# A change to a kernel

A Trainium2 kernel in raw Bass. Each change is traced through the code before it is run; then its result is given, and at the end why.

## The inputs

From the reference program:

~~~python
kernel_name = 'mk_conv_seq_d2_conv_nhwc128_r4_c4fa64'
~~~

The reference program's inputs, by name, type and shape:

~~~text
x: float32 [1, 64, 64, 32]
L0_conv_tm_ln_in_w: float32 [2, 32]
L0_conv_tm_ln_in_b: float32 [2, 32]
L0_conv_tm_ap_w: float32 [2, 32, 32]
L0_conv_tm_ap_b: float32 [2, 32]
L0_conv_tm_ag_w: float32 [2, 32, 32]
L0_conv_tm_ag_b: float32 [2, 32]
L0_conv_tm_bp_w: float32 [2, 32, 32]
L0_conv_tm_bp_b: float32 [2, 32]
L0_conv_tm_bg_w: float32 [2, 32, 32]
L0_conv_tm_bg_b: float32 [2, 32]
L0_conv_tm_g_w: float32 [2, 32, 32]
L0_conv_tm_g_b: float32 [2, 32]
L0_conv_tm_lnout_w: float32 [2, 32]
L0_conv_tm_lnout_b: float32 [2, 32]
L0_conv_tm_zo_w: float32 [2, 32, 32]
L0_conv_tm_zo_b: float32 [2, 32]
L0_conv_ta_ln_w: float32 [2, 32]
L0_conv_ta_ln_b: float32 [2, 32]
L0_conv_ta_q_w: float32 [2, 32, 128]
L0_conv_ta_k_w: float32 [2, 32, 128]
L0_conv_ta_v_w: float32 [2, 32, 128]
L0_conv_ta_b_w: float32 [2, 32, 4]
L0_conv_ta_g_w: float32 [2, 32, 128]
L0_conv_ta_g_b: float32 [2, 128]
L0_conv_ta_o_w: float32 [2, 128, 32]
L0_conv_ta_o_b: float32 [2, 32]
L0_conv_pt_ln_w: float32 [32]
L0_conv_pt_ln_b: float32 [32]
L0_conv_pt_1_w: float32 [32, 128]
L0_conv_pt_1_b: float32 [128]
L0_conv_pt_2_w: float32 [128, 32]
L0_conv_pt_2_b: float32 [32]
L1_conv_w1: float32 [32, 8]
L1_conv_b1: float32 [8]
L1_conv_gamma: float32 [8]
L1_conv_beta: float32 [8]
L1_conv_mean: float32 [8]
L1_conv_var: float32 [8]
L1_conv_w2: float32 [8, 200]
L1_conv_b2: float32 [200]
~~~

## The kernel

This version passes the check below. Parts that the changes do not touch are left out, as marked.

~~~python
from contextlib import ExitStack
import concourse.bass as bass
from concourse import mybir
ALU = mybir.AluOpType
ACT = mybir.ActivationFunctionType
F32 = mybir.dt.float32
F32R = mybir.dt.float32r
AX_X = mybir.AxisListType.X
N = 64
C = 32
GB = 128 // C
RB = N // GB
F = RB * N
HALF = F // 2
HB = RB // 2
H = 4
CH = C // 2
TAPS = 25
KS = 5
PAD = KS // 2
G8 = 8
PW = N + 2 * PAD
PH = RB + 2 * PAD
VEC = {}
# ... lines 25 to 34 left out
NVEC = VEC["b2"] + TAPS
TAW = 2 * 128 + GB * H + C
CONST = ("center", "mean", "ident", "bdscale", "pair")
def build_program(nc, z_rows, z_cols, vecs, consts, selrow, tm_w, tm_rows, ta_w, ta_qk, pt_w, inv_w1, inv_w2, out):
    with ExitStack() as ctx:
        def sb(name, cols, dt=F32, parts=128):
            return ctx.enter_context(nc.sbuf_tensor(name, [parts, cols], dt))
        signals = {}
        NORMS = ("tm0_ln", "tm0_lng", "tm0_lno", "tm1_ln", "tm1_lno", "ta0_ln")
        RAISES = {"abproj": 8, "abtanh": 8, "ab": 8, "t": 4, "tB_act": 1, "tB_dve": 1, "bhi": 1, "braw": 32, "bias_hop": 16,
# ... lines 45 to 47 left out
        def shared(name):
            for norm in NORMS:
                if name == norm + "_xn":
                    return "ln_xn", 2 * [n for n in NORMS if n not in LN_BIAS_FOLDED].index(norm)
                if name.startswith(norm + "_"):
                    return "ln_" + name[len(norm) + 1:], 2 * NORMS.index(norm)
            if name[:4] == "tail" and name[5] == "_":
                return "tail" + name[5:], 3 * int(name[4])
            for kind in ("tm", "ta"):
                if name[:2] == kind and name[2] in "01" and name[3] == "_":
                    return kind + name[3:], int(name[2]) * RAISES.get(name[4:], 2)
            return name, 0
        def sig(name):
            name = shared(name)[0]
            if name not in signals:
                signals[name] = ctx.enter_context(nc.semaphore(name))
            return signals[name]
        def at(name, count):
            return shared(name)[1] + count
        psum = ctx.enter_context(nc.psum_tensor("psum", [128, 8 * HALF], F32))
# ... lines 68 to 77 left out
        def V(name):
            return vec[:, VEC[name]:VEC[name] + 1]
        def K(name):
            i = CONST.index(name)
            return cst[:, 128 * i:128 * i + 128]
# ... lines 83 to 94 left out
        Y = sb("Y", H * F)
# ... lines 96 to 106 left out
        NE = 4
        soft = sb("soft", 8 * HALF)
        E_ = [soft[:, i * HALF:(i + 1) * HALF] for i in range(NE)]
        PN = [soft[:, i * HALF:(i + 1) * HALF] for i in (4, 5)]
        PT = [soft[:, i * HALF:(i + 1) * HALF] for i in (6, 7)]
# ... lines 112 to 115 left out
        gate = sb("gate", F)
        gateR = sb("gateR", F)
        th = sb("th", F)
        xg = gateR
        abth = soft[:, 4 * HALF:5 * HALF]
        tP = og[0:64, 0:2 * F]
        tB = og[:, 2 * F:3 * F]
        upd = og[:, 3 * F:4 * F]
        brow = y[0:16, :]
        avout = [y[:, i * 256:(i + 1) * 256] for i in range(2)]
        z1T = sb("z1T", F)
        z1R = sb("z1R", F)
        z2R = sb("z2R", F)
        z2T, z4T, z3T = z0R, z0T, z1R
        perm = [vals[:, 0:F], vals[:, F:2 * F], gate]
        arrive = [vals[:, 2 * F:3 * F], vals[:, 3 * F:4 * F], z1T]
        qk = soft[0:32, 0:2 * 2 * H * 128]
        rowraw = gate[:, 0:4 * C]
        rowhi = th[:, 0:4 * C].bitcast(F32R)
        ivw2raw = gth[:, 0:TAPS * 128]
        w2raw = Y[:, 0:2 * KS * 128]
        w2hi = Y[:, 2 * KS * 128:4 * KS * 128].bitcast(F32R)
        hid = [og[:, i * HALF:(i + 1) * HALF] for i in range(8)]
        xpad = soft[:, 0:RB * PW]
        xs = abv[:, 0:(N + 2 * PAD) * PW]
        zr = x
        zhi = gateR[:, :].bitcast(F32R)
        zst = sb("zst", F, F32R)
        NPROD = 16
        prod = [room[:, i * F:(i + 1) * F] for room in (gth, lnroom, og) for i in range(4)] + [y, z1T, z1R, z2R]
        kbuf = [gate, th]
        res = Y[:, 0:F]
        hop = [nc.dram_tensor(f"hop{i}", (128, F), F32, kind="Internal").ap() for i in range(3)]
        xhop = nc.dram_tensor("xhop", (128, RB * PW), F32, kind="Internal").ap()
        bias_hop = [nc.dram_tensor(f"bias_hop{i}", (GB * H, F), F32, kind="Internal").ap() for i in range(2)]
        def half(buf, ch):
            return buf[:, ch * HALF:(ch + 1) * HALF]
        def raw_cols(ap):
            return ap.rearrange("p (n r g) -> p n g r", n=HB, g=GB)
        def sorted_cols(ap):
            return ap.rearrange("p (n g r) -> p n g r", n=HB, g=GB)
        xpad_v = xpad[:, :].rearrange("p (a b) -> p a b", b=PW)
        xs_v = xs.rearrange("p (a b) -> p a b", b=PW)
        def window(ch):
            return xpad_v[:, HB * ch:HB * ch + HB, PAD:PAD + N]
        def rows8(ap):
            return ap.rearrange("p (a b) -> p a b", b=N)
        AB_BANKS = ((4, 5, 6, 7), (0, 1, 2, 3))
        T_ORDER = (0, 2, 1, 3)
        def unit_parts(b):
            return bank[b].rearrange("p (r a k) -> p r a k", a=2, k=C)
        TILES = 16
        LAG_T, LAG_A, LAG_G, LAG_OUT = 3, 4, 5, 6
        QUADS = 4
        def tile_of(t):
            return t // GB, t % GB
        YBANKS = ((2, 3, 6, 7), (2, 3, 6, 7))
        VBANKS = ((0, 1, 4, 5), (0, 1, 4, 5))
        GBANKS = ((2, 3, 6, 7), (4, 5, 6, 7))
        T_BANK, OUT_BANK, AV_BANK = 4, 5, 6
        def value_block(m, g, i2):
            return ((m // 2) * GB + g) * HALF + ((m % 2) * 2 + i2) * 128
        def av_pairs():
            return psum[:, AV_BANK * HALF:(AV_BANK + 2) * HALF].rearrange("p (a f) -> p a f", a=2)[:, :, 0:128].rearrange(
                "p a (i q) -> p a i q", i=2)
        def og_tile(swap, u):
            m, g = tile_of(u)
            part = og[:, 1024 * m:1024 * (m + 1)]
            if swap:
                return part.rearrange("p (q g i a) -> p g i a q", g=GB, i=2, a=2)[:, g]
            return part.rearrange("p (g i a q) -> p g i a q", g=GB, i=2, a=2)[:, g]
        def gate_tile(u):
            m, g = tile_of(u)
            return gth[:, g * F + 4 * m * N:g * F + 4 * (m + 1) * N].rearrange("p (i a q) -> p i a q", i=2, a=2)
        def rows_of(buf, m):
            return buf[:, 4 * m * N:4 * (m + 1) * N]
        def cols_of(buf, m):
            return buf.rearrange("p (n r) -> p n r", r=RB)[:, :, 4 * m:4 * m + 4]
        SHIFTS = (-2, -1, 1, 2)
        UNITS = [("B", i, None) for i in range(KS)] + [("A", i, g) for i in range(KS) for g in range(GB)]
        ON_POOL = (1, 5, 8, 10, 13, 16, 20, 22)
        ON_DVE = [u for u in range(len(UNITS)) if u not in ON_POOL]
        ACCUMULATE = [[0], [2], [3], [4]] + [[KS + GB * i + g for g in range(GB)] for i in range(KS)]
        ACC_AFTER = {5: ((1, 0), (1, 1)), 6: ((2, 0),), 7: ((3, 0),), 9: ((0, 0),), 11: ((0, 1),), 14: ((2, 1), (4, 0)),
                     17: ((3, 1), (4, 1)), 19: ((5, 0),), 20: ((5, 1),), 23: ((6, 0), (6, 1)), 24: ((7, 0), (7, 1), (8, 0), (8, 1))}
        SECOND_HALVES = [n for accs in ACC_AFTER.values() for n, ch in accs if ch == 1]
        def acc_of(unit):
            return SECOND_HALVES.index([(0 if unit == 1 else unit) in units for units in ACCUMULATE].index(True)) + 1
        def half_rows(ch):
            return slice(ch * HB * PW, (ch + 1) * HB * PW)
        def product_window(u):
            kind, i, g = UNITS[u]
            if kind == "B":
                return xpad_v[:, :, i:i + N]
            return xs_v[:, PAD + RB * g:PAD + RB * g + RB, i:i + N]
        def product_bias(u):
            kind, i, g = UNITS[u]
            if kind == "B":
                return vec[:, VEC["b2"] + KS * i + PAD:VEC["b2"] + KS * i + PAD + 1]
            return b2shift[:, i:i + 1]
        HIDDEN_BANKS = (0, 1, 3, 4, 2, 5, 6, 7)
        SECOND_BANKS = (4, 3)
        def hid_bank(n):
            return bank[HIDDEN_BANKS[n]]
        def kern_banks(i):
            return psum[:, (2 + 2 * (i % 3)) * HALF:(4 + 2 * (i % 3)) * HALF]
        WARM_START, WARM_LN, WARM_WEIGHTS = 3, 5, 2
        WARM_TRIANGLE, WARM_KERNEL = 2, 4
        LN = {
            "tm0_ln": (z0R, x, 0, (0, 1), (2, 3), "tm0_lnin", "eps5"),
            "tm0_lng": (z0T, xg, 1, (4, 5), (6, 7), "tm0_lnin", "eps5"),
            "tm0_lno": (tB, y, 0, (2, 3), (6, 7), "tm0_lnout", "eps5x16"),
            "tm1_ln": (upd, x, 0, (0, 1), (2, 3), "tm1_lnin", "eps5"),
            "tm1_lno": (tB, y, 0, (2, 3), (6, 7), "tm1_lnout", "eps5x16"),
            "ta0_ln": (upd, x, 0, (0, 1), (2, 3), "ta0_ln", "eps5"),
        }
        LN_OF_SUM = ("tm1_ln", "ta0_ln")
        LN_BIAS_FOLDED = ("tm0_lno", "tm1_lno")
        TAIL = ((z3T, "ta1_ln", True), (z4T, "pt", False))
        TAIL_QUARTERS = ((0, 2), (2, 3), (3, 4))
        TAIL_CENTRE, TAIL_VAR = (0, 2, 6), (1, 3, 7)
        def tail_room(buf, k):
            m0, m1 = TAIL_QUARTERS[k]
            return buf[:, 256 * m0:256 * m1]
        def tail_bank(b, k):
            m0, m1 = TAIL_QUARTERS[k]
            return bank[b][:, 0:256 * (m1 - m0)]
        def by_positions(ap, k):
            m0, m1 = TAIL_QUARTERS[k]
            return ap.rearrange("p (n r) -> p n r", r=4 * (m1 - m0))
        def tail_positions(buf, s, k):
            m0, m1 = TAIL_QUARTERS[k]
            if TAIL[s][2]:
                return buf.rearrange("p (n r) -> p n r", r=RB)[:, :, 4 * m0:4 * m1]
            return by_positions(buf[:, 256 * m0:256 * m1], k)
        block = ctx.enter_context(nc.Block())
        @block.sync
        def _(sp):
            for ch in range(2):
                sp.dma_start(half(z0R, ch), z_rows[:, ch * HALF:(ch + 1) * HALF]).then_inc(sig(f"in_z0R_{ch}"), 16)
            sp.dma_start(tmw[:, 0:768], tm_w[:, 0:768]).then_inc(sig("in_tmw"), 16)
            sp.dma_start(z0T[:, :], z_cols).then_inc(sig("in_z0T"), 16)
            sp.wait_ge(sig("in_tmw"), at("in_tmw", 16))
            sp.dma_start(cst[:, 256:], consts[:, 256:]).then_inc(sig("in_const"), 16)
            sp.dma_start(tmw[:, 768:], tm_w[:, 768:]).then_inc(sig("in_tmw1"), 16)
            sp.dma_start(ptw[:, :], pt_w).then_inc(sig("in_ptw"), 16)
            sp.wait_ge(sig("tm0_ab"), at("tm0_ab", 8))
            sp.dma_start(taw[:, :], ta_w).then_inc(sig("in_taw"), 16)
            sp.dma_start(ivw1[:, :], inv_w1).then_inc(sig("in_ivw1"), 16)
            sp.dma_start(qk[:, :], ta_qk).then_inc(sig("in_qk"), 16)
            sp.dma_start(ivw2raw, inv_w2).then_inc(sig("in_ivw2"), 16)
            def relayout(i, name):
                sp.wait_ge(sig(f"{name}_permuted"), at(f"{name}_permuted", 1))
                sp.dma_start(hop[i][:, :], perm[i][:, :]).then_inc(sig(f"{name}_hop"), 16)
                sp.wait_ge(sig(f"{name}_hop"), at(f"{name}_hop", 16))
                for g in range(GB):
                    sp.dma_start(arrive[i][g * C:(g + 1) * C, :].rearrange("c (s f) -> c s f", s=GB),
                                 hop[i][:, g * RB * RB:(g + 1) * RB * RB].rearrange("(s c) f -> c s f", s=GB),
                                 ).then_inc(sig(f"{name}_arrived"), 16)
            relayout(0, "z1")
            relayout(1, "gate1")
            relayout(2, "z2")
            def attention(st, s):
                sp.wait_ge(sig(f"{st}_brow"), at(f"{st}_brow", 2))
                sp.dma_start(bias_hop[s][:, :], brow).then_inc(sig(f"{st}_bias_hop"), 16)
                sp.wait_ge(sig(f"{st}_bias_hop"), at(f"{st}_bias_hop", 16))
                for part in range(2):
                    sp.dma_start(braw[part * N:(part + 1) * N, :].rearrange("q (h k) -> q h k", h=H),
                                 bias_hop[s].rearrange("(h g) (r k) -> (g r) h k", h=H, k=N)).then_inc(sig(f"{st}_braw"), 16)
            attention("ta0", 0)
            attention("ta1", 1)
            sp.wait_ge(sig("xs_zero"), at("xs_zero", 2))
            sp.wait_ge(sig("pt_z"), at("pt_z", 1))
            sp.dma_start(xhop[:, half_rows(0)], xpad[:, half_rows(0)]).then_inc(sig("xhop0"), 16)
            for ch in range(2):
                sp.wait_ge(sig(f"xhop{ch}"), at(f"xhop{ch}", 16))
                for t in range(GB):
                    to = (PAD - SHIFTS[t]) * PW
                    sp.dma_start(xs[C * t:C * t + C, to:to + N * PW].rearrange("c (g f) -> c g f", g=GB)[:, :, half_rows(ch)],
                                 xhop.rearrange("(g c) f -> c g f", c=C)[:, :, half_rows(ch)]).then_inc(sig("xs"), 16)
            sp.wait_ge(sig("inv_result0"), at("inv_result0", 1))
            sp.dma_start(out[:, 0:HALF], half(res, 0)).then_inc(sig("stored"), 16)
            sp.wait_ge(sig("stored"), at("stored", 32))
        @block.gpsimd
        def _(pool):
            pool.memset(selraw[:, :], 0.0).then_inc(sig("sel_zero"), 1)
            pool.memset(rowraw, 0.0).then_inc(sig("sel_zero"), 1)
            pool.wait_ge(sig("sel_zero"), at("sel_zero", 2))
            for ch in range(2):
                pool.dma_start(selraw[2 * ch:2 * ch + 2, N * ch:N * ch + N], selrow[:, 0:N]).then_inc(sig("in_rows"), 16)
                for s in range(2):
                    pool.dma_start(rowraw[2 * ch:2 * ch + 2, 2 * C * s:2 * C * s + 2 * C].rearrange("p (a k) -> p a k", k=C),
                                   tm_rows[:, 512 * s:512 * s + 4 * C].rearrange("p (a h k) -> p a h k", h=2, k=C)[:, :, ch]).then_inc(sig("in_rows"), 16)
            def permute(i, name, src, ready):
                pool.wait_ge(sig(ready), at(ready, 2))
                pool.tensor_copy(perm[i][:, :].rearrange("p (g n r) -> p r g n", g=GB, n=RB),
                                 src[:, :].rearrange("p (r g n) -> p r g n", g=GB, n=RB)).then_inc(sig(f"{name}_permuted"), 1)
            def settle(i, name, dst, is_gate=False):
                pool.wait_ge(sig(f"{name}_arrived"), at(f"{name}_arrived", 16 * GB))
                src = arrive[i][:, :].rearrange("p (s r n) -> p r s n", s=GB, n=RB)
                dst = dst[:, :].rearrange("p (r s n) -> p r s n", s=GB, n=RB)
                if is_gate:
                    op = pool.tensor_scalar(dst, src, 0.5, 0.5, ALU.mult, ALU.add)
                else:
                    op = pool.tensor_copy(dst, src)
                op.then_inc(sig(f"{name}_settled"), 1)
            permute(0, "z1", z1T, "tm0_z")
            pool.wait_ge(sig("tm0_lng_x"), at("tm0_lng_x", 2))
            pool.wait_ge(sig("in_ivw2"), at("in_ivw2", 16))
            pool.wait_ge(sig("z1_permuted"), at("z1_permuted", 1))
            for g in range(GB):
                raw = ivw2raw.rearrange("p (i d q) -> p i d q", d=KS, q=128)[C * g:C * g + C, :, :, C * g:C * g + C]
                stacked = w2raw[C * g:C * g + C, 0:KS * 128].rearrange("p (i t m) -> p i t m", t=GB, m=C)
                for t, d in ((0, 0), (2, 3)):
                    if g + t > 0:
                        pool.wait_ge(sig("w2_raw"), 2 * g + t // 2)
                    pool.tensor_copy(stacked[:, :, t:t + 2, :], raw[:, :, d:d + 2, :]).then_inc(sig("w2_raw"), 1)
            pool.wait_ge(sig("w2_raw"), 2 * GB)
            pool.tensor_copy(w2raw[:, KS * 128:].rearrange("p (i q) -> p i q", q=128),
                             ivw2raw.rearrange("p (i d q) -> p i d q", d=KS, q=128)[:, :, PAD, :]).then_inc(sig("w2_raw"), 1)
            pool.wait_ge(sig("in_vec"), at("in_vec", 16))
            pool.wait_ge(sig("w2_raw"), 2 * GB + 1)
            for t in range(GB):
                if t > 0:
                    pool.wait_ge(sig("b2shift"), t)
                pool.tensor_copy(b2shift[C * t:C * t + C, :],
                                 vec[C * t:C * t + C, VEC["b2"]:VEC["b2"] + TAPS].rearrange("p (i d) -> p i d", d=KS)[:, :, SHIFTS[t] + PAD],
                                 ).then_inc(sig("b2shift"), 1)
            pool.wait_ge(sig("b2shift"), GB)
            permute(1, "gate1", th, "tm1_gtanh")
            settle(0, "z1", z1R)
            settle(1, "gate1", gateR, is_gate=True)
            def attention(st, swap):
                def opened(ch):
                    for g in range(GB):
                        pool.wait_ge(sig(f"{st}_g_act"), at(f"{st}_g_act", GB * ch + g + 1))
                        part = gth[:, g * F + ch * HALF:g * F + (ch + 1) * HALF]
                        pool.tensor_scalar(part, part, 1.0, 1.0, ALU.mult, ALU.add).then_inc(sig(f"{st}_opened"), 1)
                opened(0)
                for t in range(1, TILES + LAG_G):
                    if t <= TILES:
                        u = t - 1
                        pool.wait_ge(sig(f"{st}_rinv"), at(f"{st}_rinv", u + 1))
                        if u >= 2:
                            pool.wait_ge(sig(f"{st}_ptrans"), at(f"{st}_ptrans", u - 1))
                        pool.tensor_tensor(
                            PN[u % 2][:, :].rearrange("p (a k) -> p a k", k=N),
                            E_[u % NE][:, :].rearrange("p (a k) -> p a k", k=N),
                            rinv[:, 8 * u:8 * u + 8].unsqueeze(2).broadcast_to([128, 8, N]), ALU.mult,
                        ).then_inc(sig(f"{st}_probs"), 1)
                    if t == 4:
                        opened(1)
                    if t >= LAG_G and (t - LAG_G) % 2 == 0:
                        u = t - LAG_G
                        m, g = tile_of(u)
                        pool.wait_ge(sig(f"{st}_opened"), at(f"{st}_opened", GB * (m // 2) + g + 1))
                        pool.wait_ge(sig(f"{st}_avout"), at(f"{st}_avout", u // 2 + 1))
                        pool.tensor_tensor(og_tile(swap, u).rearrange("p i a q -> p (i a) q"), gate_tile(u).rearrange("p i a q -> p (i a) q"),
                                           avout[u // 2 % 2].rearrange("p (r q) -> p r q", q=N), ALU.mult).then_inc(sig(f"{st}_og_pool"), 1)
            permute(2, "z2", z2R, "tm1_z")
            settle(2, "z2", z2T)
            attention("ta0", True)
            attention("ta1", False)
            pool.wait_ge(sig("ta1_probs"), at("ta1_probs", TILES))
            pool.wait_ge(sig("ta1_ptrans"), at("ta1_ptrans", TILES))
            pool.memset(xpad[:, :], 0.0).then_inc(sig("xpad_zero"), 1)
            pool.wait_ge(sig("ta1_av"), at("ta1_av", TILES))
            for r0 in (PAD, N):
                pool.memset(xs[:, r0 * PW:(r0 + PAD) * PW], 0.0).then_inc(sig("xs_zero"), 1)
            pool.wait_ge(sig("pt_z"), at("pt_z", 2))
            for n, u in enumerate(ON_POOL):
                pool.wait_ge(sig("inv_kbuf"), n + 1)
                kind, i, g = UNITS[u]
                if kind == "A":
                    pool.wait_ge(sig("xs"), at("xs", 32 * GB))
                if u >= NPROD:
                    pool.wait_ge(sig("inv_acc"), acc_of(u - NPROD))
                pool.tensor_tensor(rows8(prod[u % NPROD]), rows8(kbuf[n % 2][:, :]), product_window(u), ALU.mult).then_inc(sig("inv_prod_pool"), 1)
                if n == 0:
                    pool.wait_ge(sig("inv_prod_dve"), 1)
                    pool.wait_ge(sig("inv_prod_pool"), 1)
                    pool.tensor_tensor(prod[0], prod[0], prod[1], ALU.add).then_inc(sig("inv_sum"), 1)
        @block.scalar
        def _(act):
            def squares(name):
                src, dst, sset, cb, vb, w, eps = LN[name]
                for ch in range(2):
                    act.wait_ge(sig(f"{name}_centered"), at(f"{name}_centered", ch + 1))
                    nc.scalar.activation(half(sq[sset], ch), bank[cb[ch]][:, :], ACT.Square).then_inc(sig(f"{name}_sq"), 1)
            def log_variance(name, ch):
                src, dst, sset, cb, vb, w, eps = LN[name]
                act.wait_ge(sig(f"{name}_var"), at(f"{name}_var", ch + 1))
                nc.scalar.activation(half(logv[sset], ch), bank[vb[ch]][:, :], ACT.Ln, bias=V(eps)).then_inc(sig(f"{name}_logv"), 1)
            def inverse_deviation(name, ch):
                sset = LN[name][2]
                act.wait_ge(sig(f"{name}_logv"), at(f"{name}_logv", ch + 1))
                nc.scalar.activation(half(rstd[sset], ch), half(logv[sset], ch), ACT.Exp, scale=-0.5).then_inc(sig(f"{name}_rstd"), 1)
            def deviations(name):
                for ch in range(2):
                    log_variance(name, ch)
                    inverse_deviation(name, ch)
            def tail_squares(s, k):
                act.wait_ge(sig(f"tail{s}_centered"), at(f"tail{s}_centered", k + 1))
                nc.scalar.activation(tail_room(sq[0], k), tail_bank(TAIL_CENTRE[k], k), ACT.Square).then_inc(sig(f"tail{s}_sq"), 1)
            def tail_deviation(s, k):
                act.wait_ge(sig(f"tail{s}_var"), at(f"tail{s}_var", k + 1))
                nc.scalar.activation(tail_room(logv[0], k), tail_bank(TAIL_VAR[k], k), ACT.Ln, bias=V("eps5")).then_inc(sig(f"tail{s}_logv"), 1)
                act.wait_ge(sig(f"tail{s}_logv"), at(f"tail{s}_logv", k + 1))
                nc.scalar.activation(tail_room(rstd[0], k), tail_room(logv[0], k), ACT.Exp, scale=-0.5).then_inc(sig(f"tail{s}_rstd"), 1)
            def layer_norm(name, then_tanh=True, loaded=False):
                if not loaded:
                    nc.scalar.preload_act_table_set("natural_log_exp_and_others")
                squares(name)
                deviations(name)
                if then_tanh:
                    nc.scalar.preload_act_table_set("exp_and_others")
            act.dma_start(cst[:, 0:256], consts[:, 0:256]).then_inc(sig("in_stats"), 16)
            act.dma_start(vec[:, :], vecs).then_inc(sig("in_vec"), 16)
            nc.scalar.preload_act_table_set("natural_log_exp_and_others")
            squares("tm0_ln")
            act.wait_ge(sig("in_vec"), at("in_vec", 16))
            deviations("tm0_ln")
            nc.scalar.activation(bnscale[:, 0:1], V("bn_var"), ACT.Ln, bias=V("eps3")).then_inc(sig("bn_log"), 1)
            act.wait_ge(sig("bn_log"), at("bn_log", 1))
            nc.scalar.activation(bnscale[:, 1:2], bnscale[:, 0:1], ACT.Exp, scale=-0.5).then_inc(sig("bn_a"), 1)
            nc.scalar.preload_act_table_set("exp_and_others")
            def ab_tanh(st, hb):
                for g in range(GB):
                    u = GB * hb + g
                    act.wait_ge(sig(f"{st}_abproj"), at(f"{st}_abproj", u + 1))
                    if u >= 2:
                        act.wait_ge(sig(f"{st}_ab"), at(f"{st}_ab", u - 1))
                    nc.scalar.activation(
                        abth[:, (u % 2) * 256:(u % 2) * 256 + 256].rearrange("p (r k) -> p r k", k=C),
                        unit_parts(AB_BANKS[hb][g])[:, :, 1, :], ACT.Tanh, scale=0.5).then_inc(sig(f"{st}_abtanh"), 1)
            def gate_tanh(st, s, chs=(0, 1)):
                for ch in chs:
                    act.wait_ge(sig(f"{st}_gproj"), at(f"{st}_gproj", ch + 1))
                    act.wait_ge(sig("halfgb"), at("halfgb", 1))
                    nc.scalar.activation(half(th, ch), bank[4 + ch], ACT.Tanh, bias=halfgb[:, s:s + 1],
                                         scale=0.5).then_inc(sig(f"{st}_gtanh"), 1)
            def t_out(st):
                for b in (0, 1):
                    if st == "tm0" and b == 1:
                        log_variance("tm0_lng", 0)
                        log_variance("tm0_lng", 1)
                    act.wait_ge(sig(f"{st}_t"), at(f"{st}_t", T_ORDER.index(b) + 1))
                    nc.scalar.activation(tP[:, :].rearrange("m (n g c) -> m c g n", g=GB, c=C)[:, 8 * b:8 * b + 8],
                                         bank[b][0:64, :].rearrange("m (c g n) -> m c g n", c=8, g=GB),
                                         ACT.Copy).then_inc(sig(f"{st}_tP_act"), 1)
            def t_back(st):
                act.wait_ge(sig(f"{st}_ttr"), at(f"{st}_ttr", 1))
                nc.scalar.activation(sorted_cols(half(tB, 0)), raw_cols(bank[6][:, :]), ACT.Copy).then_inc(sig(f"{st}_tB_act"), 1)
            ab_tanh("tm0", 0)
            ab_tanh("tm0", 1)
            nc.scalar.preload_act_table_set("natural_log_exp_and_others")
            squares("tm0_lng")
            t_out("tm0")
            for ch in range(2):
                inverse_deviation("tm0_lng", ch)
            t_back("tm0")
            layer_norm("tm0_lno", loaded=True)
            gate_tanh("tm0", 0)
# ... lines 479 to 502 left out
                def gate(ch, g):
                    act.wait_ge(sig(f"{st}_gates"), at(f"{st}_gates", GB * ch + g + 1))
                    nc.scalar.activation(gth[:, g * F + ch * HALF:g * F + (ch + 1) * HALF], bank[GBANKS[ch][g]], ACT.Tanh,
                                         bias=halfgb[:, 2 + s:3 + s], scale=0.5).then_inc(sig(f"{st}_g_act"), 1)
                def exponentials(t):
                    act.wait_ge(sig(f"{st}_lowered"), at(f"{st}_lowered", t + 1))
                    if t >= NE:
                        act.wait_ge(sig(f"{st}_probs"), at(f"{st}_probs", t - NE + 1))
                    nc.scalar.activation(E_[t % NE], bank[t % 4], ACT.Exp).then_inc(sig(f"{st}_exp"), 1)
                def transposed_out(u):
                    act.wait_ge(sig(f"{st}_ptrans"), at(f"{st}_ptrans", u + 1))
                    if u >= 2:
                        act.wait_ge(sig(f"{st}_av"), at(f"{st}_av", u - 1))
                    nc.scalar.activation(PT[u % 2], bank[T_BANK], ACT.Copy).then_inc(sig(f"{st}_PT"), 1)
                def values_out(u):
                    act.wait_ge(sig(f"{st}_av"), at(f"{st}_av", u + 1))
                    if u >= 4:
                        act.wait_ge(sig(f"{st}_og_pool"), at(f"{st}_og_pool", u // 2 - 1))
                    nc.scalar.activation(
                        avout[u // 2 % 2][:, :].rearrange("p (i a q) -> p a i q", i=2, a=2), av_pairs(), ACT.Copy).then_inc(sig(f"{st}_avout"), 1)
# ... lines 523 to 542 left out
            def relu(n):
                act.wait_ge(sig("pt_hproj"), at("pt_hproj", n + 1))
                nc.scalar.activation(hid[n], hid_bank(n), ACT.Relu, bias=folded[:, 2:3]).then_inc(sig("pt_hact"), 1)
# ... lines 546 to 557 left out
            act.wait_ge(sig("bn_ready"), at("bn_ready", 1))
            act.wait_ge(sig("pt_z"), at("pt_z", 2))
            act.dma_start(xhop[:, half_rows(1)], xpad[:, half_rows(1)]).then_inc(sig("xhop1"), 16)
            for ch in range(2):
                act.wait_ge(sig("inv_zproj"), at("inv_zproj", ch + 1))
# ... lines 563 to 575 left out
        def _(dve):
# ... lines 577 to 601 left out
            def score_weights():
                for s in range(2):
                    dve.wait_ge(sig("qk_product"), at("qk_product", s + 1))
                    nc.vector.tensor_tensor(wyh[:, s * 512:(s + 1) * 512].rearrange("p (h m) -> p h m", h=H),
                                            bank[6 + s][:, :].rearrange("p (h m) -> p h m", h=H),
                                            K("bdscale").unsqueeze(1).broadcast_to([128, H, 128]), ALU.mult).then_inc(sig("wyh_ready"), 1)
            def attention_constants():
                dve.wait_ge(sig("in_const"), at("in_const", 16))
                nc.vector.tensor_copy(pairr[:, :], K("pair")).then_inc(sig("pair_ready"), 1)
                nc.vector.tensor_copy(identr[:, :], K("ident")).then_inc(sig("pair_ready"), 1)
            def other_weights():
                dve.wait_ge(sig("w2_raw"), at("w2_raw", 2 * GB + 1))
                nc.vector.tensor_copy(w2hi, w2raw).then_inc(sig("w2_hi"), 1)
                dve.wait_ge(sig("in_const"), at("in_const", 16))
                nc.vector.tensor_reduce(stackid[:, :], K("ident").rearrange("p (j m) -> p m j", m=C), AX_X, ALU.add).then_inc(sig("stackid"), 1)
                dve.wait_ge(sig("w2_hi"), at("w2_hi", 1))
                nc.vector.scalar_tensor_tensor(w2s[:, :], w2hi.bitcast(F32), V("lo_w"), w2raw,
                                               ALU.mult, ALU.add).then_inc(sig("w2_ready"), 1)
            def attention_weights():
                dve.wait_ge(sig("in_taw"), at("in_taw", 16))
                for s in range(2):
                    nc.vector.tensor_scalar(wohalf[:, s * C:(s + 1) * C], taw[:, s * TAW + 272:s * TAW + 304], 0.5, None,
                                            ALU.mult).then_inc(sig("wo_ready"), 1)
                dve.wait_ge(sig("bn_a"), at("bn_a", 1))
                nc.vector.tensor_tensor(bnscale[:, 2:3], bnscale[:, 1:2], V("bn_gamma"), ALU.mult).then_inc(sig("bn_b"), 1)
                nc.vector.tensor_tensor(bnscale[:, 0:1], V("bn_b1"), V("bn_mean"), ALU.subtract).then_inc(sig("bn_b"), 1)
                dve.wait_ge(sig("bn_b"), at("bn_b", 2))
                nc.vector.scalar_tensor_tensor(bnscale[:, 3:4], bnscale[:, 0:1], bnscale[:, 2:3], V("bn_beta"),
                                               ALU.mult, ALU.add).then_inc(sig("bn_ready"), 1)
            def ab_product(st):
                for hb in range(2):
                    for g in range(GB):
                        u = GB * hb + g
                        dve.wait_ge(sig(f"{st}_abtanh"), at(f"{st}_abtanh", u + 1))
                        nc.vector.scalar_tensor_tensor(
                            ab[:, :].rearrange("p (r g k) -> p r g k", g=GB, k=C)[:, HB * hb:HB * hb + HB, g, :],
                            abth[:, (u % 2) * 256:(u % 2) * 256 + 256].rearrange("p (r k) -> p r k", k=C), 1.0,
                            unit_parts(AB_BANKS[hb][g])[:, :, 0, :], ALU.add, ALU.mult).then_inc(sig(f"{st}_ab"), 1)
# ... lines 640 to 676 left out
            def tail_norm(s, k):
                w = TAIL[s][1]
                dve.wait_ge(sig(f"tail{s}_rstd"), at(f"tail{s}_rstd", k + 1))
                if s == 1:
                    nc.vector.scalar_tensor_tensor(tail_room(x, k), tail_bank(TAIL_CENTRE[k], k), V(w + "_w"), tail_room(rstd[0], k),
                                                   ALU.mult, ALU.mult).then_inc(sig("tail1_x"), 1)
                    return
                nc.vector.tensor_tensor(tail_room(xn[0], k), tail_bank(TAIL_CENTRE[k], k), tail_room(rstd[0], k),
                                        ALU.mult).then_inc(sig("tail0_xn"), 1)
                dve.wait_ge(sig("tail0_xn"), at("tail0_xn", k + 1))
                nc.vector.tensor_scalar(tail_positions(x, s, k), by_positions(tail_room(xn[0], k), k), V(w + "_w"), V(w + "_b"),
                                        ALU.mult, ALU.add).then_inc(sig("tail0_x"), 1)
            def attention(st, s, zres, znew, others, part_of):
                if s == 0:
                    layer_norm("ta0_ln")
                    score_weights()
                def residual(m):
                    for name in others if m == 0 else ():
                        dve.wait_ge(sig(name), at(name, 1))
                    dve.wait_ge(sig(f"{st}_oproj"), at(f"{st}_oproj", m + 1))
                    src = bank[OUT_BANK][:, 0:256]
                    if part_of is cols_of:
                        src = src.rearrange("p (n r) -> p n r", r=4)
                    nc.vector.scalar_tensor_tensor(part_of(znew, m), src, V(f"{st}_ob"), part_of(zres, m),
                                                   ALU.add, ALU.add).then_inc(sig(f"{st}_znew"), 1)
                def values_from(ch):
                    for g in (1, 3):
                        dve.wait_ge(sig(f"{st}_vproj"), at(f"{st}_vproj", 4 * ch + g + 1))
                        nc.vector.tensor_copy(vals[:, (4 * ch + g) * HALF:(4 * ch + g + 1) * HALF],
                                              bank[VBANKS[ch][g]]).then_inc(sig(f"{st}_v_dve"), 1)
                for ch in range(2):
                    for h in (1, 3):
                        dve.wait_ge(sig(f"{st}_yproj"), at(f"{st}_yproj", 4 * ch + h + 1))
                        nc.vector.tensor_copy(half(Y[:, h * F:(h + 1) * F], ch), bank[YBANKS[ch][h]]).then_inc(sig(f"{st}_y_dve"), 1)
                    if ch == 0:
                        values_from(0)
                dve.wait_ge(sig(f"{st}_braw"), at(f"{st}_braw", 32))
                nc.vector.tensor_copy(bhi[:, :], braw[:, :]).then_inc(sig(f"{st}_bhi"), 1)
                dve.wait_ge(sig(f"{st}_bhi"), at(f"{st}_bhi", 1))
                for again in range(2):
                    nc.vector.scalar_tensor_tensor(bst[:, :].rearrange("p (h a k) -> p h a k", h=H, a=2)[:, :, again, :],
                                                   bhi[:, :].bitcast(F32).rearrange("p (h k) -> p h k", h=H), V("lo_pair"),
                                                   braw[:, :].rearrange("p (h k) -> p h k", h=H), ALU.mult, ALU.add).then_inc(sig(f"{st}_bst"), 1)
                values_from(1)
                def maximum(t):
                    dve.wait_ge(sig(f"{st}_scores"), at(f"{st}_scores", t + 1))
                    nc.vector.tensor_reduce(mx[:, 8 * t:8 * t + 8], bank[t % 4].rearrange("p (a k) -> p a k", k=N), AX_X, ALU.max,
                                            negate=True).then_inc(sig(f"{st}_max"), 1)
                maximum(0)
                for t in range(TILES + LAG_OUT):
                    if t + 1 < TILES:
                        maximum(t + 1)
                    if 1 <= t <= TILES:
                        u = t - 1
                        dve.wait_ge(sig(f"{st}_exp"), at(f"{st}_exp", u + 1))
                        nc.vector.tensor_reduce(rsum[:, 8 * u:8 * u + 8], E_[u % NE].rearrange("p (a k) -> p a k", k=N),
                                                AX_X, ALU.add).then_inc(sig(f"{st}_sum"), 1)
                        dve.wait_ge(sig(f"{st}_sum"), at(f"{st}_sum", u + 1))
                        nc.vector.reciprocal(rinv[:, 8 * u:8 * u + 8], rsum[:, 8 * u:8 * u + 8]).then_inc(sig(f"{st}_rinv"), 1)
                    if LAG_A <= t < TILES + LAG_A and (t - LAG_A) % 2 == 1:
                        u = t - LAG_A
                        m, g = tile_of(u)
                        dve.wait_ge(sig(f"{st}_opened"), at(f"{st}_opened", GB * (m // 2) + g + 1))
                        dve.wait_ge(sig(f"{st}_av"), at(f"{st}_av", u + 1))
                        nc.vector.tensor_tensor(og_tile(part_of is cols_of, u).rearrange("p i a q -> p a i q"),
                                                gate_tile(u).rearrange("p i a q -> p a i q"), av_pairs(), ALU.mult).then_inc(sig(f"{st}_og_dve"), 1)
                    if t >= LAG_OUT and (t - LAG_OUT) % GB == GB - 1:
                        residual((t - LAG_OUT) // GB)
                    if t == TILES + 1:
                        tail_norm(s, 0)
                tail_norm(s, 1)
            attention_weights()
            attention("ta0", 0, z2T, z3T, ("z2_settled",), cols_of)
            tail_norm(0, 2)
            attention("ta1", 1, z3T, z4T, (), rows_of)
            def relu(n):
                dve.wait_ge(sig("pt_hproj"), at("pt_hproj", n + 1))
                nc.vector.tensor_scalar(hid[n], hid_bank(n), folded[:, 2:3], 0.0, ALU.add, ALU.max).then_inc(sig("pt_hdve"), 1)
            def padded_result(ch):
                dve.wait_ge(sig("xpad_zero"), at("xpad_zero", 1))
                dve.wait_ge(sig("pt_hused"), at("pt_hused", ch + 1))
                nc.vector.scalar_tensor_tensor(window(ch), rows8(bank[SECOND_BANKS[ch]][:, :]), V("pt_b2"), rows8(half(z4T, ch)),
                                               ALU.add, ALU.add).then_inc(sig("pt_z"), 1)
            relu(1)
            relu(3)
            tail_norm(1, 2)
            padded_result(0)
            relu(5)
            relu(7)
            padded_result(1)
            for ch in range(2):
                dve.wait_ge(sig("inv_zr"), at("inv_zr", ch + 1))
                nc.vector.tensor_copy(half(zhi, ch), half(zr, ch)).then_inc(sig("inv_zhi"), 1)
                dve.wait_ge(sig("inv_zhi"), at("inv_zhi", ch + 1))
                nc.vector.scalar_tensor_tensor(half(zst, ch), half(zhi, ch).bitcast(F32), V("lo_z"), half(zr, ch),
                                               ALU.mult, ALU.add).then_inc(sig("inv_zst"), 1)
            dve.wait_ge(sig("b2shift"), at("b2shift", GB))
            for u in ON_DVE:
                kind, i, g = UNITS[u]
                if kind == "A":
                    dve.wait_ge(sig("xs"), at("xs", 32 * GB))
                elif u == 0:
                    dve.wait_ge(sig("pt_z"), 2)
                dve.wait_ge(sig("inv_kern"), u + 1)
                if u >= NPROD:
                    dve.wait_ge(sig("inv_acc"), acc_of(u - NPROD))
                nc.vector.scalar_tensor_tensor(rows8(prod[u % NPROD]), rows8(kern_banks(u)), product_bias(u), product_window(u),
                                               ALU.add, ALU.mult).then_inc(sig("inv_prod_dve"), 1)
            dve.wait_ge(sig("inv_done"), 1)
            nc.vector.tensor_copy(half(res, 0), bank[0][:, :]).then_inc(sig("inv_result0"), 1)
        @block.tensor
        def _(pe):
            mm = nc.tensor.matmul
            def keep_warm(b, n, operand=cst):
                for _ in range(n):
                    mm(bank[b][:, 0:256], operand[:, 0:128], operand[:, 0:256], start=True, stop=True, skip_group_check=True)
            def centre(name, waits):
                src, dst, sset, cb, vb, w, eps = LN[name]
                for ch in range(2):
                    for who, count in waits[ch]:
                        pe.wait_ge(sig(who), at(who, count))
                    mm(bank[cb[ch]], K("center"), half(src, ch), start=name not in LN_OF_SUM, stop=True,
                       skip_group_check=True).then_inc(sig(f"{name}_centered"), 1)
            def centre_residual(name, residual):
                for ch in range(2):
                    mm(bank[LN[name][3][ch]], K("center"), half(residual, ch), start=True, stop=False, skip_group_check=True)
            def variance(name):
                src, dst, sset, cb, vb, w, eps = LN[name]
                for ch in range(2):
                    pe.wait_ge(sig(f"{name}_sq"), at(f"{name}_sq", ch + 1))
                    mm(bank[vb[ch]], K("mean"), half(sq[sset], ch), start=True, stop=True).then_inc(sig(f"{name}_var"), 1)
            def layer_norm(name, waits, warm=None):
                centre(name, waits)
                variance(name)
                if warm is None:
                    warm = WARM_LN - 1 if name in LN_BIAS_FOLDED else WARM_LN
                keep_warm(0 if name.endswith("lno") else 4, warm)
            def tail_centre(s, k):
                pe.wait_ge(sig(f"ta{s}_znew"), at(f"ta{s}_znew", k + 2))
                if k < 2:
                    pe.wait_ge(sig(f"ta{s}_exp"), at(f"ta{s}_exp", (13, 15)[k]))
                mm(by_positions(tail_bank(TAIL_CENTRE[k], k), k), K("center"), tail_positions(TAIL[s][0], s, k),
                   start=True, stop=True, skip_group_check=True).then_inc(sig(f"tail{s}_centered"), 1)
            def tail_variance(s, k):
                pe.wait_ge(sig(f"tail{s}_sq"), at(f"tail{s}_sq", k + 1))
                if k < 2:
                    pe.wait_ge(sig(f"ta{s}_exp"), at(f"ta{s}_exp", (14, 16)[k]))
                mm(tail_bank(TAIL_VAR[k], k), K("mean"), tail_room(sq[0], k), start=True, stop=True,
                   skip_group_check=True).then_inc(sig(f"tail{s}_var"), 1)
            pe.wait_ge(sig("blank"), at("blank", 1))
            keep_warm(4, WARM_START, sq[0])
            pe.wait_ge(sig("in_stats"), at("in_stats", 16))
            layer_norm("tm0_ln", ([("in_z0R_0", 16)], [("in_z0R_1", 16)]), 0)
            def query_key_products():
                pe.wait_ge(sig("in_qk"), at("in_qk", 16))
                for s in range(2):
                    for h in range(H):
                        q0 = s * 1024 + h * 128
                        last = mm(bank[6 + s][:, h * 128:(h + 1) * 128], qk[:, q0:q0 + 128], qk[:, q0 + 512:q0 + 640], start=True, stop=True)
                    last.then_inc(sig("qk_product"), 1)
            def ab_biases(st, s, hb):
                pe.wait_ge(sig("rows_ready"), at("rows_ready", 2))
                for g in range(GB):
                    b = AB_BANKS[hb][g]
                    if s == 1 and hb == 0 and g == GB - 1:
                        keep_warm(b, WARM_WEIGHTS)
                    mm(bank[b].rearrange("p (r k) -> p r k", k=2 * C), selr[:, :],
                       rows[:, 2 * C * s:2 * C * s + 2 * C].unsqueeze(1).broadcast_to([128, HB, 2 * C]),
                       start=True, stop=False, skip_group_check=True)
            def ab_projections(st, s, hb):
                name = ("in_tmw", "in_tmw1")[s]
                pe.wait_ge(sig(name), at(name, 16))
                pe.wait_ge(sig(f"{st}_ln_x"), at(f"{st}_ln_x", 1 + hb))
                for r in range(HB):
                    for ch in range(2):
                        for g in range(GB):
                            r0 = (HB * hb + r) * N
                            w0 = s * 768 + g * 128
                            w = tmw[C * g:C * g + C, w0:w0 + 128].rearrange("p (a h k) -> p a h k", h=2, k=C)[:, :, ch, :]
                            last = mm(bank[AB_BANKS[hb][g]][N * ch:N * ch + N, 2 * C * r:2 * C * r + 2 * C].rearrange("p (a k) -> p a k", k=C),
                                      x[C * g:C * g + C, r0:r0 + N], w, start=False, stop=True, skip_group_check=True)
                            if r == HB - 1 and ch == 1:
                                last.then_inc(sig(f"{st}_abproj"), 1)
            def gate_projection(st, s, src, src_name, b0, chs=(0, 1)):
                for ch in chs:
                    pe.wait_ge(sig(src_name), at(src_name, ch + 1))
                    mm(bank[b0 + ch], tmw[:, s * 768 + 512:s * 768 + 640], half(src, ch), start=True, stop=True).then_inc(sig(f"{st}_gproj"), 1)
            def triangle(st, lhs_kind, between):
                pe.wait_ge(sig(f"{st}_ab"), at(f"{st}_ab", 8))
                for c in [hf * CH + cc for cc in range(CH) for hf in range(2)]:
                    hf, cc = c // CH, c % CH
                    if c == CH // 2:
                        between()
                    kept = ab[64 * hf:64 * hf + 64, :].rearrange("p (m k) -> p m k", k=C)
                    moved = ab[64 * hf:64 * hf + 64, :].rearrange("p (r g k) -> p g r k", g=GB, k=C)
                    last = mm(bank[c // 8][0:64, (c % 8) * N:(c % 8 + 1) * N].rearrange("p (g r) -> p g r", g=GB),
                              kept[:, :, lhs_kind * CH + cc], moved[:, :, :, (1 - lhs_kind) * CH + cc], start=True, stop=True)
                    if c % 8 == 7:
                        last.then_inc(sig(f"{st}_t"), 1)
# ... lines 876 to 912 left out
            def in_first_gap():
                gate_projection("tm0", 0, xg, "tm0_lng_x", 4)
                centre_residual("tm1_ln", z0T)
# ... lines 916 to 925 left out
            def in_gap():
                pe.wait_ge(sig("z1_settled"), at("z1_settled", 1))
                centre_residual("ta0_ln", z1R)
# ... lines 929 to 941 left out
                def factors(ch):
                    if ch == 1:
                        pe.wait_ge(sig(f"{st}_y_act"), at(f"{st}_y_act", 2))
                        pe.wait_ge(sig(f"{st}_y_dve"), at(f"{st}_y_dve", 2))
                    for h in range(H):
                        pe.wait_ge(sig("wyh_ready"), at("wyh_ready", 2 if s == 1 or h == 3 else 1))
                        mm(bank[YBANKS[ch][h]], wyh[:, s * 512 + h * 128:s * 512 + (h + 1) * 128], half(x, ch),
                           start=True, stop=True).then_inc(sig(f"{st}_yproj"), 1)
                def values(ch):
                    if ch == 0:
                        pe.wait_ge(sig(f"{st}_brow"), at(f"{st}_brow", 2))
                    else:
                        pe.wait_ge(sig(f"{st}_v_act"), at(f"{st}_v_act", 2))
                        pe.wait_ge(sig(f"{st}_v_dve"), at(f"{st}_v_dve", 2))
                    for j in range(4):
                        for g in range(GB):
                            r = 8 * ch + 2 * j
                            last = mm(bank[VBANKS[ch][g]][:, 128 * j:128 * j + 128], x[C * g:C * g + C, r * N:(r + 2) * N], taw[C * g:C * g + C, w0:w0 + 128],
                                      start=True, stop=True, skip_group_check=True)
                            if j == 3:
                                last.then_inc(sig(f"{st}_vproj"), 1)
                def gates(ch):
                    for g in range(GB):
                        mm(bank[GBANKS[ch][g]], taw[C * g:C * g + C, w0 + 128:w0 + 256], x[C * g:C * g + C, ch * HALF:(ch + 1) * HALF],
                           start=True, stop=True, skip_group_check=True).then_inc(sig(f"{st}_gates"), 1)
# ... lines 967 to 1063 left out
            def hidden(ch):
                pe.wait_ge(sig("in_ptw"), at("in_ptw", 16))
                pe.wait_ge(sig("tail1_x"), at("tail1_x", 2 * ch + 1))
                if ch == 0:
                    pe.wait_ge(sig("tail1_logv"), at("tail1_logv", 2))
                for g in range(GB):
                    mm(hid_bank(4 * ch + g), ptw[C * g:C * g + C, g * 128:(g + 1) * 128], x[C * g:C * g + C, ch * HALF:(ch + 1) * HALF],
                       start=True, stop=True, skip_group_check=True).then_inc(sig("pt_hproj"), 1)
# ... lines 1072 to 1078 left out
            def second_layer(ch):
                pe.wait_ge(sig("pt_hact"), 2 * ch + 2)
                pe.wait_ge(sig("pt_hdve"), 2 * ch + 2)
                for g in range(GB):
                    last = mm(bank[SECOND_BANKS[ch]][C * g:C * g + C, :], ptw[:, 512:512 + C], hid[4 * ch + g], start=True, stop=True,
                              skip_group_check=True)
                last.then_inc(sig("pt_hused"), 1)
            def kernel_hidden(ch):
                pe.wait_ge(sig("pt_z"), at("pt_z", ch + 1))
                mm(rows8(bank[ch][:, :]), ivw1[:, :], window(ch), start=True, stop=True).then_inc(sig("inv_zproj"), 1)
            second_layer(0)
# ... lines 1090 to 1098 left out
            def wait_product(u):
                if u == 0:
                    pe.wait_ge(sig("inv_sum"), 1)
                elif u in ON_POOL:
                    pe.wait_ge(sig("inv_prod_pool"), ON_POOL.index(u) + 1)
                else:
                    pe.wait_ge(sig("inv_prod_dve"), ON_DVE.index(u) + 1)
# ... lines 1106 to 1135 left out
def kernel(**inputs):
# ... lines 1137 to 1141 left out
    def blocked(m):
        return np.ascontiguousarray(m.reshape(GB, RB, N, C).transpose(0, 3, 1, 2).reshape(128, F))
    def diag(w):
        o = np.zeros((GB, C, GB, w.shape[1]), f4)
        for g in range(GB):
            o[g, :, g] = w
        return o.reshape(128, -1)
    def rep(v):
        return np.tile(v, (GB,) + (1,) * (v.ndim - 1))
    z = a["x"][0]
    vecs = np.zeros((128, NVEC), f4)
    def put(name, v):
        vecs[:, VEC[name]] = v
    def zparts(v):
        return np.tile(v, 128 // G8)
# ... lines 1157 to 1174 left out
    vecs[:, VEC["b2"]:VEC["b2"] + TAPS] = np.tile(a["inv_b2"].reshape(TAPS, G8).T, (128 // G8, 1))
# ... lines 1176 to 1182 left out
    for s in range(2):
        def columns(w):
            halves = [w[k][..., CH * ch:CH * ch + CH] for kinds in (("ap", "bp"), ("ag", "bg")) for ch in range(2) for k in kinds]
            return np.concatenate(halves, -1)
        tm_w.append(diag(columns({k: a[f"tm_{k}_w"][s] for k in ("ap", "bp", "ag", "bg")})))
        tm_w += [diag(a["tm_g_w"][s]), diag(a["tm_zo_w"][s])]
        row = np.tile(columns({k: a[f"tm_{k}_b"][s] for k in ("ap", "bp", "ag", "bg")}), GB)
        tm_rows.append(np.stack([row, row]))
    ta_w, ta_qk = [], []
    for s in range(2):
# ... lines 1193 to 1195 left out
        for k in ("ta_k_w", "ta_q_w"):
            w = a[k][s].reshape(C, H, C).transpose(2, 1, 0)
            ta_qk.append(np.tile(w[:, :, None, :], (1, 1, GB, 1)).reshape(C, H * 128))
# ... lines 1199 to 1214 left out
    for name, v in arrays.items():
        arrays[name] = np.ascontiguousarray(v)
        args.append(nc.dram_tensor(name, v.shape, F32, kind="ExternalInput").ap())
    args.append(nc.dram_tensor("result", (128, F), F32, kind="ExternalOutput").ap())
# ... lines 1219 to 1222 left out
~~~

## The check

Each version is built for the chip and then run in the instruction-level simulator with its race detector on. The run must end, and the outputs must be finite and agree with the reference within bounds. A version can fail by a data race, a semaphore race, a deadlock, NaN or inf, wrong values, a read of memory that it has not written, or a refusal by the build. The simulator fills memory that was never written with NaN and refuses most reads of bytes that still belong to an earlier tile.

## Change 1, to the kernel above

~~~diff
--- before.py
+++ after.py
@@ -201,6 +201,11 @@
         SECOND_HALVES = [n for accs in ACC_AFTER.values() for n, ch in accs if ch == 1]
         def acc_of(unit):
             return SECOND_HALVES.index([(0 if unit == 1 else unit) in units for units in ACCUMULATE].index(True)) + 1
+        def images(t):
+            to = (PAD - SHIFTS[t]) * PW
+            return xs[C * t:C * t + C, to:to + N * PW].rearrange("c (g f) -> c g f", g=GB)
+        OTHER_BLOCKS = ((0, 1, 4), (1, 0, 1), (1, 2, 4), (2, 0, 2), (2, 3, 4), (3, 0, 3))
+        XS_LANDED = 16 * 6
         def half_rows(ch):
             return slice(ch * HB * PW, (ch + 1) * HB * PW)
         def product_window(u):
@@ -289,10 +294,9 @@
             sp.dma_start(xhop[:, half_rows(0)], xpad[:, half_rows(0)]).then_inc(sig("xhop0"), 16)
             for ch in range(2):
                 sp.wait_ge(sig(f"xhop{ch}"), at(f"xhop{ch}", 16))
-                for t in range(GB):
-                    to = (PAD - SHIFTS[t]) * PW
-                    sp.dma_start(xs[C * t:C * t + C, to:to + N * PW].rearrange("c (g f) -> c g f", g=GB)[:, :, half_rows(ch)],
-                                 xhop.rearrange("(g c) f -> c g f", c=C)[:, :, half_rows(ch)]).then_inc(sig("xs"), 16)
+                for t, g0, g1 in OTHER_BLOCKS:
+                    sp.dma_start(images(t)[:, g0:g1, half_rows(ch)],
+                                 xhop.rearrange("(g c) f -> c g f", c=C)[:, g0:g1, half_rows(ch)]).then_inc(sig(f"xs{ch}"), 16)
             sp.wait_ge(sig("inv_result0"), at("inv_result0", 1))
             sp.dma_start(out[:, 0:HALF], half(res, 0)).then_inc(sig("stored"), 16)
             sp.wait_ge(sig("stored"), at("stored", 32))
@@ -382,12 +386,20 @@
             pool.wait_ge(sig("ta1_av"), at("ta1_av", TILES))
             for r0 in (PAD, N):
                 pool.memset(xs[:, r0 * PW:(r0 + PAD) * PW], 0.0).then_inc(sig("xs_zero"), 1)
-            pool.wait_ge(sig("pt_z"), at("pt_z", 2))
+            pool.wait_ge(sig("xs_zero"), at("xs_zero", 2))
+            for ch in range(2):
+                pool.wait_ge(sig("pt_z"), at("pt_z", ch + 1))
+                for t in range(GB):
+                    if ch + t > 0:
+                        pool.wait_ge(sig("xs_own"), GB * ch + t)
+                    pool.tensor_copy(images(t)[:, t, half_rows(ch)], xpad[C * t:C * t + C, half_rows(ch)]).then_inc(sig("xs_own"), 1)
+            pool.wait_ge(sig("xs_own"), 2 * GB)
             for n, u in enumerate(ON_POOL):
                 pool.wait_ge(sig("inv_kbuf"), n + 1)
                 kind, i, g = UNITS[u]
                 if kind == "A":
-                    pool.wait_ge(sig("xs"), at("xs", 32 * GB))
+                    pool.wait_ge(sig("xs0"), XS_LANDED)
+                    pool.wait_ge(sig("xs1"), XS_LANDED)
                 if u >= NPROD:
                     pool.wait_ge(sig("inv_acc"), acc_of(u - NPROD))
                 pool.tensor_tensor(rows8(prod[u % NPROD]), rows8(kbuf[n % 2][:, :]), product_window(u), ALU.mult).then_inc(sig("inv_prod_pool"), 1)
@@ -774,7 +786,9 @@
             for u in ON_DVE:
                 kind, i, g = UNITS[u]
                 if kind == "A":
-                    dve.wait_ge(sig("xs"), at("xs", 32 * GB))
+                    dve.wait_ge(sig("xs0"), XS_LANDED)
+                    dve.wait_ge(sig("xs1"), XS_LANDED)
+                    dve.wait_ge(sig("xs_own"), 2 * GB)
                 elif u == 0:
                     dve.wait_ge(sig("pt_z"), 2)
                 dve.wait_ge(sig("inv_kern"), u + 1)
~~~

### Trace

1. The diff, hunk by hunk.
 - Helpers: `images(t)`, a view of `xs` on partitions 32t..32t+31; `OTHER_BLOCKS`, six triples (t, g0, g1); `XS_LANDED = 96`.
 - SP: two rounds of four DMAs on `xs` become two rounds of six, on `xs0` and `xs1`.
 - Pool: the wait `pt_z` 2 becomes a wait on `xs_zero` 2 and eight `tensor_copy` from `xpad` into `xs`, counted by the new `xs_own`. Its A units then wait for `xs0` and `xs1`.
 - DVE: its A units wait for `xs0`, `xs1` and `xs_own` 8 in place of `xs` 128.

2. Geometry. PW = 68, RB = 16, HB = 8. `xpad` is `soft[:, 0:1088]`; `xs` is 68 rows of 68, or 4624 columns of `abv`. `images(t)` starts at row 4, 3, 1, 0 for t = 0, 1, 2, 3 and spans 64 rows, so the last row is 67, 66, 64, 63: inside `xs`. The rearrange gives [32, 4, 1088]. `half_rows(0)` is 0:544 and `half_rows(1)` is 544:1088, both inside a block. `half_rows` is defined after `images`, but `images` does not use it; the callers do, and they run later.

3. Is every block of every image still written, and once? t=0: own 0, DMA 1..3. t=1: own 1, DMA 0 and 2..3. t=2: own 2, DMA 0..1 and 3. t=3: own 3, DMA 0..2. Four blocks each, none twice. Rows for the own blocks: t=0 rows 4..19, t=1 rows 19..34, t=2 rows 33..48, t=3 rows 48..63. The DMA blocks on the same partitions end or begin exactly there, for example t=1 block 0 at rows 3..18 and block 2 at rows 35..50. Copies and DMAs in flight together therefore touch different bytes.

4. Does the own copy carry the right data? The old DMA read `xhop.rearrange("(g c) f -> c g f", c=C)`, so block g came from partitions 32g..32g+31 of `xhop`, a straight image of `xpad`. For g = t that is `xpad[C * t:C * t + C, ...]`, and the destination partitions are also 32t..32t+31. No partition crossing is needed, so a lane engine can do it. Both operands are [32, 544]. The last trip, ch=1, t=3, reads columns 544..1087 of partitions 96..127 and writes rows 56..63 of `xs`, which is the second half of block 3. The values agree with the old path.

5. Legality. Pool reads and writes SBUF only, with no PSUM operand. Starts are at partitions 0, 32, 64, 96, and dim 0 steps one partition. Integer indexing of a middle dim gives a plain contiguous run of 544 elements. The DMA pieces have matching shapes: [32, 3, 544] against [32, 3, 544] for (0, 1, 4), and [32, 1, 544] for (1, 0, 1). `xs` already took uncast data from an F32 DRAM tensor on the SP queue, where the Trainium skill says casts are not available, so the copy also moves F32 to F32.

6. Is `xpad` complete when Pool reads it? For ch=0, Pool waits `pt_z` 1. `padded_result(0)` waits `xpad_zero` 1 and writes `window(0)`, rows 0..7, then increments. The pad columns come from Pool's own memset, ordered through `xpad_zero` to DVE to `pt_z`. While Pool reads columns 0..543, DVE may write `window(1)`, whose columns begin at 544: disjoint. For ch=1 Pool waits `pt_z` 2. Both increments come from DVE, whose queue is strict FIFO, so the value 1 names the first half.

7. Could an own copy overwrite attention data still in use in `abv`? Pool has already waited `ta1_av` at TILES before the memsets, so the matmuls that read the value tiles are complete. The SP writes to the same bytes rested on that same fact through `xs_zero`, plus `pt_z` 1. Pool holds both directly.

8. The memsets cover rows 2, 3 and 64, 65. The own rows 4..63 do not meet them, and `pool.wait_ge(sig("xs_zero"), at("xs_zero", 2))` orders them anyway. The DMAs do meet them (t=0 block 3 reaches rows 64 and 65; t=3 block 0 has rows 2 and 3); SP still waits `xs_zero` 2 first. The zero rows that remain reach DVE through `xs_zero` to SP to `xs0`.

9. Semaphore counts. Six DMAs of 16 give 96 on `xs0` and 96 on `xs1`; each waiter asks for 96, the whole total, so no partial mixture can meet it. This matters because the Trainium skill's DMA page warns that intermediate values do not tell which bytes landed. `xs_own`: the trip ch=0, t=0 has no wait; t=1 waits 1; ch=1, t=0 waits 4; ch=1, t=3 waits 7; after the loop, 8. Each wait names one serialized copy. Eight is the final value, which DVE also asks for. `shared()` leaves all three names alone: none begins with tail, tm or ta. The net is two more semaphores; the printed names do not allow a complete total.

10. Readers. `product_window` for A reads rows 2..65 on all 128 partitions. DVE's first A unit is u=6 (5 is Pool's) and it waits for 96, 96 and 8. Pool's first A unit, u=5, follows `xs_own` 8 and the two DMA waits. The skill's GPSIMD page warns that consecutive Pool instructions are no barrier between cores; here the wait on 8 stands between the copies and the products. Pool's unit 1, a B unit, reads both halves of `xpad`; the removed `pt_z` 2 wait is recovered by the ch=1 trip.

11. Can the new Pool work close a cycle? The copies need `pt_z` 1 and 2 and `xs_zero`, all produced without any product. DVE's u=0, 2, 3, 4 do not wait for `xs_own`, and Pool's `inv_prod_dve` 1 is met by u=0. SP needs `xhop0` and `xhop1`; the second is issued by ACT after `pt_z` 2 and does not wait on Pool's new copies. There is no loop of waits.

12. Does anything unseen still use the old `xs` semaphore? Both printed waits and the single increment are replaced. Parts of accumulate and kernel are left out; the printed PE code waits for products, and `accumulate` has no evident need of `xs`. The verdict stays with the printed lines.

13. Weighing. No fault was found. The riskiest new access is the Pool copy into `xs` read by DVE A units, closed by `dve.wait_ge(sig("xs_own"), 2 * GB)`; its source is closed by `pool.wait_ge(sig("pt_z"), at("pt_z", ch + 1))`. The forecast is a pass with unchanged values, the remaining doubt being the uncounted semaphores.

Verdict before the run: it passes the check (chance of passing: 92 in 100).

### Result

The version passed the check. It also gave the right result on a Trainium2 chip.

## Why change 1 passed

A near version failed with a data race:

~~~text
RaceCondition: Serialization hazard (Pool instruction with Q7 core 0 reading SBUF partitions 96-111 then Pool instruction with Q7 core 6 reading SBUF partitions 96-111): the earlier instruction is Pool instruction #107 and engine Pool is only synchronized with Pool instructions through #106 when the current instruction issues; two Q7 cores both reading, or both writing, the same 16 SBUF partitions at the same time can corrupt data and hang the Pool engine (seen on trn2 hardware). Make the Pool engine wait for the earlier instruction's completion before it issues the current one.
Earlier instruction:
[cut]
~~~

From that version to this one:

~~~diff
--- before.py
+++ after.py
@@ -394,4 +394,5 @@
                         pool.wait_ge(sig("xs_own"), GB * ch + t)
                     pool.tensor_copy(images(t)[:, t, half_rows(ch)], xpad[C * t:C * t + C, half_rows(ch)]).then_inc(sig("xs_own"), 1)
+            pool.wait_ge(sig("xs_own"), 2 * GB)
             for n, u in enumerate(ON_POOL):
                 pool.wait_ge(sig("inv_kbuf"), n + 1)
@@ -400,5 +401,4 @@
                     pool.wait_ge(sig("xs0"), XS_LANDED)
                     pool.wait_ge(sig("xs1"), XS_LANDED)
-                    pool.wait_ge(sig("xs_own"), 2 * GB)
                 if u >= NPROD:
                     pool.wait_ge(sig("inv_acc"), acc_of(u - NPROD))
~~~

The weak point is the step from the last own copy to the first Pool product. `pool.tensor_copy(images(t)[:, t, half_rows(ch)], xpad[C * t:C * t + C, half_rows(ch)])` with t = 3 starts at partition 96, so Pool core 0 takes partitions 96 to 111. The first product, u = 1, is a B unit: its operands start at partition 0, so core 6 takes the same partitions while reading `kbuf` and `xpad`. The rule, from the message, is that two Q7 cores may not both read, or both write, the same 16 partitions at once, so Pool must wait for the earlier instruction's completion.

In this version `pool.wait_ge(sig("xs_own"), 2 * GB)` stands before the product loop and holds u = 1 until all eight copies are done. The near version had that wait only under `if kind == "A":`, which u = 1 skips. The last `xs_own` wait ahead of u = 1 was then the one before the last copy, value 7, covering seven copies. That fits "only synchronized with Pool instructions through #106" and the unfinished #107. The message does not name the pair by lines, but core 0 on partitions 96 to 111 means operands that start at 96. Of the eight copies only those with t = 3 start there, and the one with ch = 0 is covered by the later waits of value 4 and up. The pair is therefore copy ch = 1, t = 3 and the next Pool instruction, product u = 1. The waits on `pt_z` and `inv_kbuf` do not cover a Pool copy's completion.

The trace in hindsight. The forecast was right. Step 10 decided it: "the wait on 8 stands between the copies and the products" names the line that matters, and its word "products" takes in unit 1, though the step ties unit 1 only to the `pt_z` wait. It did not name the hazard, in which operands starting at 96 and at 0 put cores 0 and 6 on the same partitions; it cited the skill's read-after-write warning between cores. One number in step 6 is off: `window(1)` begins at column 546, not 544, because it skips PAD = 2 columns of row 8; the two ranges are disjoint all the same. Steps 9 and 12 left two doubts: the semaphore total and a hidden user of `xs` in left-out lines. The pass settles both for this build, as neither produced a failure.

To carry over. When Pool copies on a partition slice precede a Pool instruction starting at another partition, count the Q7 cores from each operand's start and check that a completion wait covers the last copy before the very next instruction, not only before some later kind.
